# A change to a kernel

A Trainium2 kernel in Tile for eight cores. Each change is traced through the code before it is run; then its result is given, and at the end why.

## The inputs

From the reference program:

~~~python
kernel_name = 'mk_macaron_d1_jaxref_r4_3e321f'
_drawn_inputs = setup_float32
def setup_float32(seed: int=0):
    np.random.seed(seed)
    _w = jnp.asarray
    def _L0_attn_setup():
        import jax, jax.numpy as jnp
        import numpy as np
        D_MODEL = 256
        N_HEADS = 16
        K_TOP = 64
        D_HEAD = D_MODEL // N_HEADS
        key = jax.random.key(0)
        ks = jax.random.split(key, 9)
        B, L = (8, 1024)
        bound = 1.0 / np.sqrt(D_MODEL)
        lin = lambda k: jax.random.uniform(k, (D_MODEL, D_MODEL), jnp.float32, -bound, bound)
        vec = lambda k: jax.random.uniform(k, (D_MODEL,), jnp.float32, -bound, bound)
        return {'query': jax.random.normal(ks[0], (B, L, D_MODEL), jnp.float32), 'Wq': lin(ks[1]), 'bq': vec(ks[2]), 'Wk': lin(ks[3]), 'bk': vec(ks[4]), 'Wv': lin(ks[5]), 'bv': vec(ks[6]), 'Wo': lin(ks[7]), 'bo': vec(ks[8])}
    _L0_attn_in = _L0_attn_setup()
    def _L0_ffn_setup():
        import jax, jax.numpy as jnp
        import numpy as np
        B, S, H, E = (2, 2048, 256, 8)
        SCALE = 0.5
        key = jax.random.key(0)
        k1, k2 = jax.random.split(key)
        x = jax.random.normal(k1, (B, S, H), dtype=jnp.float32)
        gate_w = jax.random.normal(k2, (E, H), dtype=jnp.float32) * 0.02
        coeff = SCALE * (1.0 + 0.05 * jnp.arange(E, dtype=jnp.float32))
        expert_w = coeff[:, None, None] * jnp.eye(H, dtype=jnp.float32)
        return {'x': x, 'gate_w': gate_w, 'expert_w': expert_w}
    _L0_ffn_in = _L0_ffn_setup()
    _d = {'L0_attn_query': _L0_attn_in['query'], 'L0_attn_Wq': _L0_attn_in['Wq'], 'L0_attn_bq': _L0_attn_in['bq'], 'L0_attn_Wk': _L0_attn_in['Wk'], 'L0_attn_bk': _L0_attn_in['bk'], 'L0_attn_Wv': _L0_attn_in['Wv'], 'L0_attn_bv': _L0_attn_in['bv'], 'L0_attn_Wo': _L0_attn_in['Wo'], 'L0_attn_bo': _L0_attn_in['bo'], 'L0_ffn_gate_w': _L0_ffn_in['gate_w'], 'L0_ffn_expert_w': _L0_ffn_in['expert_w']}
    _x0 = _d['L0_attn_query']
    _d['L0_attn_query'] = jax.random.normal(jax.random.fold_in(jax.random.key(0), 1), (16, 1024, 256), dtype=_x0.dtype)
    del _x0
    return _d
def setup_float32(seed=0):
    import zlib
    import numpy as np
    out = dict(_drawn_inputs(seed))
    spreads = {}
    factors = {'L0_attn_Wq': 5.775,
     'L0_attn_bq': 7.62,
     'L0_attn_Wk': 8.0,
     'L0_attn_bk': 8.0,
     'L0_attn_Wv': 8.0,
     'L0_attn_bv': 7.388,
     'L0_attn_Wo': 4.629,
     'L0_attn_bo': 2.874}
    for name, (base, spread) in spreads.items():
        noise = np.random.default_rng([zlib.crc32(name.encode()), seed]).standard_normal(out[name].shape)
        drawn = base * np.exp(spread * noise) if base else spread * noise
        out[name] = jnp.asarray(drawn.astype(out[name].dtype))
    for name, factor in factors.items():
        out[name] = (out[name] * factor).astype(out[name].dtype)
    return out
def setup_inputs():
    return {k: jnp.asarray(v).astype(jnp.bfloat16) for k, v in setup_float32(0).items()}
~~~

## The kernel

This version passes the check below.

~~~python
import numpy as np
import concourse.bass as bass
import concourse.tile as tile
from concourse import mybir
from concourse.libnrt import (
    PhysicalAddress,
    get_dma_mask_from_physical,
    logical_to_physical_core_id,
)
F32 = mybir.dt.float32
F16 = mybir.dt.float16
BF16 = mybir.dt.bfloat16
ALU = mybir.AluOpType
ACTF = mybir.ActivationFunctionType
AX = mybir.AxisListType
P = 128
L = 1024
D = 256
E = 8
NS = 8
NF = 258
TOPK = 64
QS = 1.0 / 256.0
BIG = 1.0e30
def input_shard_spec():
    return {"L0_attn_query": (("core_a", "core_b", "hbm"), None, None)}
def _tokens():
    p = np.arange(P)
    tok = np.zeros((4, P), np.int64)
    for j in range(2):
        tok[j] = 2 * p + j
        tok[2 + j] = 512 - tok[j]
    tok[2, 0] = 256
    return tok
def _constants():
    tok = _tokens()
    two_pi = 2.0 * np.pi / L
    fe = 2 * np.arange(257)
    fo = 2 * np.arange(256) + 1
    fw = np.zeros((P, 4, 2, NF))
    for j in range(2):
        n = tok[j]
        fw[:, 0, j, :257] = np.cos(two_pi * np.outer(n, fe))
        fw[:, 1, j, :256] = np.cos(two_pi * np.outer(n, fo))
        fw[:, 2, j, :257] = -np.sin(two_pi * np.outer(n, fe))
        fw[:, 3, j, :256] = -np.sin(two_pi * np.outer(n, fo))
        for i in range(4):
            c = 257 - i % 2
            fw[:, i, j, c] = fw[:, i, j, :c].sum(1) / 513.0
    alt = np.where(np.arange(256) % 2 == 0, 1.0, -1.0)
    fw[0, :, 0] = 0.0
    fw[0, 0, 0, 0:257:2] = 1.0
    fw[0, 0, 0, 257] = 129.0 / 513.0
    fw[0, 3, 0, :256] = -0.5 * alt
    xr = np.zeros((3, NF))
    xr[0, 1:257:2] = 1.0
    xr[0, 257] = 128.0 / 513.0
    xr[1, :256] = 1.0
    xr[1, 256] = 256.0 / 513.0
    xr[2, :256] = 0.5 * alt
    fw = fw.reshape(P, 8, NF)
    fwl = fw[:, 0:4] - fw[:, 0:4].astype(np.float16).astype(np.float64)
    iv = np.zeros((P, 8, 4 * P))
    ivx = np.zeros((P, 2, P))
    tt = tok.reshape(-1)
    for c in range(8):
        g = c % 4
        f = 2 * (128 * (g % 2) + np.arange(P)) + (1 if g >= 2 else 0)
        ang = two_pi * np.outer(f, tt)
        if c < 4:
            iv[:, c] = np.where(f == 0, 1.0, 2.0)[:, None] * np.cos(ang)
            if g >= 2:
                iv[:, c, 0] = 0.0
                ivx[:, g - 2, 0] = 2.0
        else:
            iv[:, c] = -2.0 * np.sin(ang)
    iv = np.concatenate([iv.reshape(P, -1), ivx.reshape(P, -1)], axis=1)
    gs = np.zeros((P, 2, 2, 64))
    ex = np.zeros((P, 2, 2, P))
    for m in range(2):
        for par in range(2):
            for c in range(P):
                r = par * 32 + 8 * m + c // 16
                gs[c, m, par, r] = 1.0
                ex[r, m, par, c] = 1.0
    ident = np.eye(P)
    flip = ident[::-1]
    flip0 = np.zeros((P, P))
    for p in range(P):
        flip0[(P - p) % P, p] = 1.0
    small = np.concatenate([ident, flip, flip0, gs.reshape(P, -1), ex.reshape(P, -1)], axis=1)
    fwc = np.concatenate([fw.reshape(P, -1), fwl.reshape(P, -1)], axis=1)
    sw = np.zeros((64, 132))
    for r in range(32):
        sw[32 + r, 128 + r // 8] = 1.0
    for r in range(64):
        sw[r, (r + 32) % 64] = 1.0
        sw[r, 64 + r] = 1.0
        sw[r, 64 + (r + 32) % 64] = 1.0
    rs = np.zeros((32, E + 4 * P))
    for r in range(32):
        rs[r, r % E] = 1.0
        rs[r, E + (r // E) * P:E + (r // E + 1) * P] = 1.0
    return rs.astype(np.float16), fwc.astype(np.float16), small.astype(np.float16), iv.astype(np.float16), sw.astype(np.float32), xr.reshape(1, -1).astype(np.float16)
def kernel(tc: tile.TileContext, ins: dict, outs: list) -> None:
    nc = tc.nc
    x = ins["L0_attn_query"]
    out = outs[0]
    rs_np, fw_np, small_np, iv_np, sw_np, xr_np = _constants()
    fw_d = nc.inline_tensor(fw_np, name="c_fw")
    xr_d = nc.inline_tensor(xr_np, name="c_xr")
    rs_d = nc.inline_tensor(rs_np, name="c_rs")
    small_d = nc.inline_tensor(small_np, name="c_small")
    iv_d = nc.inline_tensor(iv_np, name="c_iv")
    sw_d = nc.inline_tensor(sw_np, name="c_sw")
    NSM = small_np.shape[1]
    from contextlib import ExitStack
    with ExitStack() as es:
        ec = es.enter_context
        cp = ec(tc.tile_pool(name="consts", bufs=1))
        dp = ec(tc.tile_pool(name="dram", bufs=2, space=bass.MemoryType.DRAM))
        wk = ec(tc.tile_pool(name="work", bufs=2))
        w1 = ec(tc.tile_pool(name="work1", bufs=1))
        sm = ec(tc.tile_pool(name="small", bufs=3))
        pT = ec(tc.tile_pool(name="pT", bufs=1, space=bass.MemoryType.PSUM))
        pF = ec(tc.tile_pool(name="pF", bufs=2, space=bass.MemoryType.PSUM))
        pA = ec(tc.tile_pool(name="pA", bufs=2, space=bass.MemoryType.PSUM))
        pS = ec(tc.tile_pool(name="pS", bufs=1, space=bass.MemoryType.PSUM))
        nc.scalar.preload_act_table_set("natural_log_exp_and_others")
        small = cp.tile([P, NSM], F16, name="smallc")
        C0 = 3 * P
        C1 = C0 + 256 + 512
        C2 = 8 * NF
        fwt = w1.tile([P, 12 * NF], F16, tag="fwb", name="fwt")
        ident = small[:, 0:P]
        flip = small[:, P:2 * P]
        flip0 = small[:, 2 * P:C0]
        gs = small[:, C0:C0 + 256].rearrange("p (m q r) -> p m q r", m=2, q=2)
        ex = small[:, C0 + 256:C1].rearrange("p (m q r) -> p m q r", m=2, q=2)
        fw = fwt[:, 0:C2].rearrange("p (a f) -> p a f", f=NF)
        fwl = fwt[:, C2:12 * NF].rearrange("p (a f) -> p a f", f=NF)
        xin, xraw = [], []
        for b in range(2):
            xin.append(wk.tile([P, NS, D], BF16, tag="xa", bufs=4, name=f"xin{b}"))
            xraw.append(cp.tile([P, 4, D], BF16, name=f"xraw{b}"))
        def load_x(b):
            q = x[b, :, :].rearrange("(h q p i) c -> p q h (i c)", h=2, q=2, i=2)
            nc.sync.dma_start(out=xin[b][:].rearrange("p (h t) c -> p h (t c)", h=2)[:, :, 0:2 * D], in_=q[:, 0])
            nc.scalar.dma_start(out=xraw[b][:].rearrange("p (h i) c -> p h (i c)", h=2), in_=q[:, 1])
        gw = cp.tile([E, D], BF16, name="gw")
        nc.sync.dma_start(out=gw[:], in_=ins["L0_ffn_gate_w"][:, :])
        nc.scalar.dma_start(out=small[:, 0:C0], in_=small_d[:, 0:C0])
        load_x(0)
        rsel = cp.tile([32, E + 4 * P], F16, name="rsel")
        nc.sync.dma_start(out=rsel[:], in_=rs_d[:, :])
        wld = w1.tile([P, E, 2, D], BF16, tag="xn", name="wld")
        sw = cp.tile([64, 132], F32, name="sw")
        nc.sync.dma_start(out=sw[:], in_=sw_d[:, :])
        for q in range(2):
            nc.sync.dma_start(out=wld[:, q * 4:q * 4 + 4], in_=ins["L0_ffn_expert_w"][q * 4:q * 4 + 4, :, :].rearrange("e (t p) h -> p e t h", p=P))
        load_x(1)
        wq = {}
        for nm in ("q", "k", "v", "o"):
            wq[nm] = cp.tile([P, 2, D], BF16, name=f"w{nm}")
        brow = cp.tile([P, 4, D], BF16, name="brow")
        ivt = w1.tile([P, 34 * P], F16, tag="ivb", name="iv")
        iv = ivt[:, 0:32 * P].rearrange("p (c n) -> p c n", c=8)
        ivx = ivt[:, 32 * P:34 * P].rearrange("p (c n) -> p c n", c=2)
        nc.gpsimd.memset(brow[:], 0.0)
        xrow = cp.tile([P, 3, NF], F16, name="xrow")
        nc.gpsimd.memset(xrow[:], 0.0)
        def late_loads(md):
            nc.sync.dma_start(out=fwt[:], in_=fw_d[:, :])
            nc.sync.dma_start(out=xrow[0:1].rearrange("p a f -> p (a f)"), in_=xr_d[:, :])
            for nm in ("q", "k", "v", "o"):
                nc.sync.dma_start(out=wq[nm][:], in_=ins[f"L0_attn_W{nm}"][:, :].rearrange("(k p) c -> p k c", p=P))
            for i, nm in enumerate(("q", "k", "v", "o")):
                nc.sync.dma_start(out=brow[0:1, i, :], in_=ins[f"L0_attn_b{nm}"][:].rearrange("(a c) -> a c", a=1))
            nc.sync.dma_start(out=small[:, C0:C1], in_=small_d[:, C0:C1])
            nc.sync.dma_start(out=ivt[:], in_=iv_d[:, :])
        epst = cp.tile([P, 4], F32, name="epst")
        nc.gpsimd.memset(epst[:], -0.5)
        tiny = cp.tile([P, 1], F32, name="tiny")
        nc.gpsimd.memset(tiny[:], 1e-30)
        epsv = cp.tile([P, 1], F32, name="epsv")
        nc.gpsimd.memset(epsv[:], 1e-5)
        ewt = cp.tile([P, E], F32, name="ewt")
        for e in range(E):
            nc.gpsimd.memset(ewt[:, e:e + 1], float(E - e))
        sel = cp.tile([P, 72], BF16, name="sel")
        nc.gpsimd.memset(sel[:], 0.0)
        nc.gpsimd.memset(sel[:, 39:71].rearrange("p (s e) -> p s e", e=E)[:, :, 0:1], 1.0)
        ohTs = []
        for i in range(4):
            t = cp.tile([P, P], F16, name=f"ohT{i}")
            nc.gpsimd.memset(t[64:P, :], 0.0)
            ohTs.append(t)
        sblk = cp.tile([P, 4, D], F16, name="sblk")
        nc.gpsimd.memset(sblk[64:P], 0.0)
        bpat = cp.tile([P, 2, 2], BF16, name="bpat")
        nc.gpsimd.memset(bpat[:], 0.0)
        nc.gpsimd.memset(bpat[0:1, 0, 0:1], 1024.0)
        bm = cp.tile([P, 2], F16, name="bm")
        nc.gpsimd.memset(bm[:], 0.0)
        nc.gpsimd.memset(bm[0:1, 0:1], 1024.0 / 513.0)
        opat = cp.tile([P, P], BF16, name="opat")
        nc.gpsimd.memset(opat[:], 0.0)
        nc.gpsimd.memset(opat[0:1, 0:1], 1024.0)
        e0 = cp.tile([P, P], F16, name="e0")
        nc.gpsimd.memset(e0[:], 0.0)
        nc.gpsimd.memset(e0[0:1, 0:1], 1.0)
        flipn = cp.tile([P, P], F16, name="flipn")
        nc.vector.tensor_copy(flipn[:], flip0)
        nc.gpsimd.memset(flipn[0:1, :], 0.0)
        identb = cp.tile([P, P], BF16, name="identb")
        nc.vector.tensor_copy(identb[:], ident)
        gmean = cp.tile([E, 1], F32, name="gmean")
        nc.vector.tensor_reduce(gmean[:], gw[:], axis=AX.X, op=ALU.add)
        nc.vector.tensor_scalar_mul(gmean[:], gmean[:], -1.0 / D)
        gc = w1.tile([E, D], F32, tag="en", bufs=2, name="gc")
        nc.vector.tensor_scalar(gc[:], gw[:], gmean[:], None, ALU.add)
        gh = w1.tile([E, 2, D], BF16, tag="sc", bufs=2, name="gh")
        nc.vector.tensor_copy(gh[:, 0, :], gc[:])
        nc.vector.tensor_tensor(gh[:, 1, :], gc[:], gh[:, 0, :], ALU.subtract)
        G1 = E + 1
        gt = cp.tile([P, 2, 2, G1], BF16, name="gt")
        nc.gpsimd.memset(gt[:, :, 0, E:G1], 1.0 / D)
        nc.gpsimd.memset(gt[:, :, 1, E:G1], 0.0)
        ptg = pT.tile([P, 2, 2, E], BF16, tag="pt")
        for k in range(2):
            for v in range(2):
                nc.tensor.transpose(ptg[:, k, v, :], gh[:, v, k * P:(k + 1) * P], identb[0:E, 0:E])
        nc.vector.tensor_copy(gt[:, :, :, 0:E], ptg[:])
        wt = cp.tile([P, 2, E, D], BF16, name="wt")
        def prep_w():
            for e in range(E):
                pt = pF.tile([P, 2, 2, P], BF16, tag="py", name="pwt")
                for t in range(2):
                    for k in range(2):
                        nc.tensor.transpose(pt[:, k, t, :], wld[:, e, t, k * P:(k + 1) * P], identb[:])
                src = pt[:].rearrange("p k t c -> p k (t c)")
                if e % 2 == 0:
                    nc.scalar.copy(wt[:, :, e, :], src)
                else:
                    nc.vector.tensor_copy(wt[:, :, e, :], src)
        def prep_w2():
            pws = pS.tile([64, D], F32, tag="ps")
            for e in range(E):
                for k in range(2):
                    nc.tensor.matmul(pws[:], lhsT=sel[:, 7 - e:71 - e], rhs=wt[:, k, e, :],
                                     start=(e == 0 and k == 0), stop=(e == E - 1 and k == 1))
            for s in range(4):
                nc.vector.tensor_scalar(sblk[0:64, s, :], pws[:], sw[:, 128 + s:129 + s], -1.0, ALU.mult, ALU.mult)
        def norm(dst, src, s0, n, fast):
            st = sm.tile([P, 4, 6], F32, tag="bnst", bufs=4)
            mv = sm.tile([P, 4, 2], F32, tag="bnmv", bufs=4)
            rs = sm.tile([P, 4], F32, tag="rn", bufs=4)
            nb = sm.tile([P, 4], F32, tag="nb", bufs=4)
            for i in range(n):
                nc.vector.bn_stats(st[:, i, :], src[:, s0 + i, :])
                nc.vector.bn_aggr(mv[:, i, :], st[:, i, :])
            nc.scalar.activation(rs[:, 0:n], mv[:, 0:n, 1], ACTF.Ln, bias=epsv[:])
            nc.scalar.activation(rs[:, 0:n], rs[:, 0:n], ACTF.Exp, scale=-0.5)
            nc.vector.scalar_tensor_tensor(nb[:, 0:n], mv[:, 0:n, 0], -1.0, rs[:, 0:n], ALU.mult, ALU.mult)
            for i in range(n):
                if i < n - fast:
                    nc.scalar.activation(dst[:, s0 + i, :], src[:, s0 + i, :], ACTF.Identity, bias=nb[:, i:i + 1], scale=rs[:, i:i + 1])
                else:
                    nc.vector.tensor_scalar(dst[:, s0 + i, :], src[:, s0 + i, :], rs[:, i:i + 1], nb[:, i:i + 1], ALU.mult, ALU.add)
        pTS = [(pT, "pt"), (pS, "ps")]
        MIR = [6, 7, 4, 5]
        nffn = [0]
        def ffn_prep(src, idt, tdt, base, fast=0, early=False):
            xT = wk.tile([P, 2, NS * P], tdt, tag="xT")
            groups, mds, nrs = [], [], []
            for hh in (range(2) if early else ()):
                st = sm.tile([P, 4, 6], F32, tag="bnst", bufs=4)
                mv = sm.tile([P, 4, 2], F32, tag="bnmv", bufs=4)
                for i in range(4):
                    nc.vector.bn_stats(st[:, i, :], src[:, hh * 4 + i, :])
                    nc.vector.bn_aggr(mv[:, i, :], st[:, i, :])
                nrs.append(mv)
            for hh in range(2):
                pt = pT.tile([P, 2, 4 * P], tdt, tag="pt")
                for k in range(2):
                    for s in range(4):
                        nc.tensor.transpose(pt[:, k, s * P:(s + 1) * P], src[:, hh * 4 + s, k * P:(k + 1) * P], idt)
                nc.scalar.copy(xT[:, :, hh * 512:(hh + 1) * 512], pt[:])
                ps = pT.tile([P, 4, G1], F32, tag="pt")
                for s in range(4):
                    o = (hh * 4 + s) * P
                    for k in range(2):
                        for v in range(2):
                            nc.tensor.matmul(ps[:, s, :], lhsT=xT[:, k, o:o + P], rhs=gt[:, k, v, :],
                                             start=(k == 0 and v == 0), stop=(k == 1 and v == 1))
                mx = sm.tile([P, 4, 1], F32, tag="mx")
                oh = sm.tile([P, 4, E], F32, tag="oh")
                oh16 = sm.tile([P, 2, 4, E], F16, tag="oh16")
                nmu = sm.tile([P, 4], F32, tag="nmu", bufs=8)
                nc.vector.tensor_reduce(mx[:], ps[:, :, 0:E], axis=AX.X, op=ALU.max)
                nc.vector.tensor_tensor(oh[:], ps[:, :, 0:E], mx[:].broadcast_to([P, 4, E]), ALU.is_ge)
                nc.vector.tensor_tensor(oh[:], oh[:], ewt[:].unsqueeze(1).broadcast_to([P, 4, E]), ALU.mult)
                nc.vector.tensor_reduce(mx[:], oh[:], axis=AX.X, op=ALU.max)
                nc.vector.tensor_tensor(oh16[:, 0], oh[:], mx[:].broadcast_to([P, 4, E]), ALU.is_equal)
                nc.vector.tensor_tensor(oh16[:, 1], oh16[:, 0], ps[:, :, E:G1].broadcast_to([P, 4, E]), ALU.mult)
                nc.vector.tensor_scalar_mul(nmu[:].unsqueeze(2), ps[:, :, E:G1], -1.0)
                po = pT.tile([8 * E, P], F16, tag="pt")
                nc.tensor.transpose(po[:], oh16[:].rearrange("p v s e -> p (v s e)"), ident)
                ohT = ohTs[nffn[0] % 4]
                nffn[0] += 1
                nc.vector.tensor_copy(ohT[0:64, :], po[:])
                mk = wk.tile([P, 4, E, P], F16, tag="mk", bufs=3)
                if hh < fast:
                    bd = w1.tile([32, E, P], F16, tag="bd")
                    nc.vector.tensor_tensor(bd[:], ohT[0:32, :].unsqueeze(1).broadcast_to([32, E, P]),
                                            rsel[:, 0:E].unsqueeze(2).broadcast_to([32, E, P]), ALU.mult)
                    for s in range(4):
                        pm = pA.tile([P, 2, 512], F32, tag="pa")
                        for h in range(2):
                            nc.tensor.matmul(pm[:, h, :], lhsT=rsel[:, E + s * P:E + (s + 1) * P],
                                             rhs=bd[:, h * 4:h * 4 + 4, :], start=True, stop=True)
                        nc.scalar.copy(mk[:, s], pm[:].rearrange("p h (e n) -> p (h e) n", n=P))
                else:
                    md = dp.tile([4 * E, P], F16, tag="md", bufs=4)
                    mds.append(md)
                    nc.sync.dma_start(out=md[:], in_=ohT[0:4 * E, :])
                    for q in range(2):
                        nc.sync.dma_start(out=mk[:, q * 2:q * 2 + 2].rearrange("p s e n -> p (s e n)"),
                                          in_=md[q * 2 * E:(q + 1) * 2 * E].rearrange("r n -> (r n)").partition_broadcast(P))
                groups.append((ohT, mk, nmu, nrs[hh] if early else None))
            return xT, tdt, src, base, groups, (mds + [None])[0]
        def ffn_slots(st, dst, hh, done=None):
            xT, tdt, src, base, groups, _ = st
            ohT, mk, nmu, mv = groups[hh]
            vs = sm.tile([P, 4], F32, tag="vs", bufs=6)
            rs = sm.tile([P, 4], F32, tag="rs", bufs=6)
            for s in (range(4) if mv is None else ()):
                jk = sm.tile([P, D], F16, tag="jk", bufs=1)
                nc.scalar.activation(jk[:], src[:, hh * 4 + s, :], ACTF.Square, bias=nmu[:, s:s + 1], accum_out=vs[:, s:s + 1])
            if mv is None:
                nc.scalar.activation(rs[:], vs[:], ACTF.Ln, bias=epsv[:], scale=1.0 / D)
            else:
                nc.scalar.activation(rs[:], mv[:, :, 1], ACTF.Ln, bias=epsv[:])
            nc.scalar.activation(rs[:], rs[:], ACTF.Exp, scale=-0.5)
            hr = sm.tile([P, 4], F32, tag="hr", bufs=6)
            hs = sm.tile([P, 4], F32, tag="hs", bufs=6)
            hb = sm.tile([P, 4], F32, tag="hb", bufs=6)
            nc.vector.tensor_scalar_mul(hr[:], rs[:], 0.5)
            nc.vector.tensor_scalar(hs[:], rs[:], 0.5, 1.0, ALU.mult, ALU.add)
            nc.vector.scalar_tensor_tensor(hb[:], nmu[:], 0.5, rs[:], ALU.mult, ALU.mult)
            for s in range(4):
                nc.scalar.activation(base[:, hh * 4 + s, :], src[:, hh * 4 + s, :], ACTF.Identity,
                                     bias=hb[:, s:s + 1], scale=hs[:, s:s + 1])
            for s in range(4):
                if s % 2 == 0:
                    py = pF.tile([P, 2, D], F32, tag="py")
                o = (hh * 4 + s) * P
                xm = wk.tile([P, 2, E, P], tdt, tag="xm", bufs=3)
                for k in range(2):
                    nc.vector.tensor_tensor(xm[:, k], xT[:, k, o:o + P].unsqueeze(1).broadcast_to([P, E, P]), mk[:, s], ALU.mult)
                for k in range(2):
                    for e in range(E):
                        nc.tensor.matmul(py[:, s % 2], lhsT=xm[:, k, e, :], rhs=wt[:, k, e, :],
                                         start=(k == 0 and e == 0), stop=False)
                nc.tensor.matmul(py[:, s % 2], lhsT=ohT[:], rhs=sblk[:, s, :], start=False, stop=True)
                for q in ((s - 1, s) if s % 2 else ()):
                    nc.vector.scalar_tensor_tensor(dst[:, hh * 4 + q, :], py[:, q % 2], hr[:, q:q + 1],
                                                   base[:, hh * 4 + q, :], ALU.mult, ALU.add)
                if done and s % 2:
                    done(s // 2)
                yield
        def ffn_mm(st, dst, hh, done=None):
            for _ in ffn_slots(st, dst, hh, done):
                pass
        def ffn_all(st, dst, done):
            for hh in range(2):
                yield from ffn_slots(st, dst, hh, done and (lambda h: done(hh, h)))
        def step(gen, n):
            for _ in range(n):
                next(gen, None)
        def after(gen, n, *marks):
            with ExitStack() as ms:
                for ins in marks:
                    ms.enter_context(tc.issue_after(ins.ins))
                for _ in range(n):
                    next(gen)
        def mirror(pf, src, c0=None):
            nc.tensor.matmul(pf[:, 0, :], lhsT=(flip0 if c0 is None else flipn[:]), rhs=src(0), start=True, stop=c0 is None)
            if c0 is not None:
                nc.tensor.matmul(pf[:, 0, :], lhsT=e0[:], rhs=c0, start=False, stop=True)
            nc.tensor.matmul(pf[:, 1, :], lhsT=flip, rhs=src(1), start=True, stop=True)
        def attn(b, x1, x2, at_):
            xn = w1.tile([P, NS, D], F32, tag="xn")
            S32 = w1.tile([P, 4, D], F32, tag="S32")
            E32 = [w1.tile([P, 2, D], F32, tag=f"qs{h}", name=f"E32_{h}") for h in range(2)]
            S = w1.tile([P, 4, D], F16, tag="S")
            Sl = w1.tile([P, 4, D], F16, tag="Sl")
            XY = w1.tile([P, 4, D], F16, tag="XY")
            Dl = w1.tile([P, 4, D], F16, tag="Dl")
            D32 = w1.tile([P, D], F32, tag="D32")
            D0 = w1.tile([P, 2, D], F16, tag="D0")
            A_, B_, C_, D_ = (xn[:, i:i + 2] for i in (0, 2, 4, 6))
            norm(xn, x1, 0, 4, 0)
            yield
            norm(xn, x1, 4, 2, 0)
            nc.vector.tensor_tensor(S32[:, 2:4], B_, C_, ALU.add)
            nc.gpsimd.tensor_tensor(XY[:, 2:4], C_, B_, ALU.subtract)
            norm(xn, x1, 6, 2, 2)
            nc.vector.tensor_tensor(S32[:, 0:2], A_, D_, ALU.add)
            for h, op in ((0, ALU.add), (1, ALU.subtract)):
                nc.vector.tensor_tensor(E32[h][:], S32[:, 0:2], S32[:, 2:4], op)
                nc.scalar.copy(S[:, 2 * h:2 * h + 2], E32[h][:])
            nc.gpsimd.tensor_tensor(XY[:, 0:2], A_, D_, ALU.subtract)
            for h in range(2):
                nc.vector.tensor_tensor(Sl[:, 2 * h:2 * h + 2], E32[h][:], S[:, 2 * h:2 * h + 2], ALU.subtract)
            for h, op in ((0, ALU.add), (1, ALU.subtract)):
                nc.gpsimd.tensor_tensor(Dl[:, 2 * h:2 * h + 2], XY[:, 0:2], XY[:, 2:4], op)
            nc.gpsimd.tensor_tensor(D32[:], xn[:, 0, :], xn[:, 6, :], ALU.subtract)
            nc.scalar.copy(D0[:, 0], D32[:])
            nc.gpsimd.tensor_tensor(D0[:, 1], D32[:], D0[:, 0], ALU.subtract)
            yield
            FT, FL = [], []
            for m in range(2):
                ft = w1.tile([P, 2, 2, NF], F16, tag=f"ft{m}")
                fl = w1.tile([P, 2, NF], F16, tag=f"fl{m}")
                cs = slice(m * P, (m + 1) * P)
                for ri in range(2):
                    pa = pA.tile([P, 2, 512], F32, tag="pa")
                    for par in range(2):
                        mms = []
                        for j in range(2):
                            a, t = (ri * 2 + par) * 2 + j, par * 2 + j
                            if ri == 1:
                                mms.append((Dl[:, t, cs], fw[:, a, :]))
                            else:
                                mms.append((S[:, t, cs], fw[:, a, :]))
                                mms.append((S[:, t, cs], fwl[:, a, :]))
                        if ri == 0:
                            for j in range(2):
                                mms.append((Sl[:, par * 2 + j, cs], fw[:, par * 2 + j, :]))
                            for l in ((S[:, 2, cs], Sl[:, 2, cs]) if par == 0 else (D0[:, 0, cs], D0[:, 1, cs])):
                                mms.append((l, xrow[:, par, :]))
                        elif par == 1:
                            mms.append((Dl[:, 0, cs], xrow[:, 2, :]))
                        for i, (l, r) in enumerate(mms):
                            at_["spectrum"] = nc.tensor.matmul(pa[:, par, 0:NF], lhsT=l, rhs=r, start=(i == 0), stop=(i == len(mms) - 1))
                    nc.scalar.copy(ft[:, ri], pa[:, :, 0:NF])
                    if ri == 0:
                        nc.vector.tensor_tensor(fl[:], pa[:, :, 0:NF], ft[:, 0], ALU.subtract)
                FT.append(ft)
                FL.append(fl)
            yield
            def proj(w, bi, m, ri):
                pa = pA.tile([P, 2, 512], F32, tag="pa")
                for par in range(2):
                    mms = [(wq[w][:, k, m * P:(m + 1) * P], FT[k][:, ri, par, :]) for k in range(2)]
                    if ri == 0 and w != "v":
                        mms += [(wq[w][:, k, m * P:(m + 1) * P], FL[k][:, par, :]) for k in range(2)]
                    for i, (l, r) in enumerate(mms):
                        at_[w] = nc.tensor.matmul(pa[:, par, 0:NF], lhsT=l, rhs=r, start=(i == 0), stop=(i == len(mms) - 1 and ri == 1))
                    if ri == 0:
                        if par == 0:
                            nc.tensor.matmul(pa[:, 0, 0:2], lhsT=brow[:, bi, m * P:(m + 1) * P], rhs=bpat[:, 0, :],
                                             start=False, stop=True)
                        else:
                            nc.tensor.matmul(pa[:, 1, 256:258], lhsT=brow[:, bi, m * P:(m + 1) * P], rhs=bm[:, 0:2],
                                             start=False, stop=True)
                return pa
            Qs, qre, qim, mags, prods = [], [], [], [], []
            for m in range(2):
                pr = proj("q", 0, m, 0)
                qs = w1.tile([P, 2, NF], F32, tag=f"qs{m}")
                nc.vector.tensor_scalar_mul(qs[:], pr[:, :, 0:NF], QS)
                Qs.append(qs)
                qr = sm.tile([P, 1], F32, tag="qr", bufs=4)
                nc.vector.tensor_copy(qr[:], pr[:, 1, 256:257])
                nc.vector.tensor_tensor(qr[:], pr[:, 0, 257:258], qr[:], ALU.add)
                qre.append(qr)
                sqr = wk.tile([P, 2, NF], F32, tag="sqr")
                nc.scalar.activation(sqr[:], pr[:, :, 0:NF], ACTF.Square, scale=QS)
                pi = proj("q", 0, m, 1)
                sqi = wk.tile([P, 2, NF], F32, tag="sqi", bufs=1)
                nc.scalar.activation(sqi[:], pi[:, :, 0:NF], ACTF.Square, scale=QS)
                qi = sm.tile([P, 1], F32, tag="qi", bufs=4)
                nc.vector.tensor_copy(qi[:], pi[:, 1, 256:257])
                nc.vector.tensor_tensor(qi[:], pi[:, 0, 257:258], qi[:], ALU.add)
                qim.append(qi)
                (nc.gpsimd if m == 0 else nc.vector).tensor_tensor(sqr[:], sqr[:], sqi[:], ALU.add)
                mag = wk.tile([P, 2, NF], F16, tag="mag")
                nc.scalar.activation(sqr[:], sqr[:], ACTF.Ln, bias=tiny[:], scale=64.0)
                nc.scalar.activation(mag[:], sqr[:], ACTF.Exp, scale=0.5)
                mags.append(mag)
            for m in range(2):
                pk = proj("k", 1, m, 0)
                pd = wk.tile([P, 2, NF], F32, tag="pd")
                nc.vector.tensor_tensor(pd[:], pk[:, :, 0:NF], Qs[m][:], ALU.mult)
                prods.append(pd)
            pe_ = pS.tile([64, NF], F32, tag="ps")
            for m in range(2):
                for par in range(2):
                    nc.tensor.matmul(pe_[:], lhsT=gs[:, m, par, :], rhs=mags[m][:, par, :],
                                     start=(m == 0 and par == 0), stop=(m == 1 and par == 1))
            en = w1.tile([64, NF], F32, tag="en", bufs=2)
            nc.vector.tensor_copy(en[:], pe_[:])
            nc.vector.memset(en[0:64, 257:258], -1.0)
            nc.vector.memset(en[32:64, 256:257], -1.0)
            psc = pS.tile([64, NF], F32, tag="ps")
            for m in range(2):
                for par in range(2):
                    nc.tensor.matmul(psc[:], lhsT=gs32[:, m, par, :], rhs=prods[m][:, par, :],
                                     start=(m == 0 and par == 0), stop=(m == 1 and par == 1))
            sc = w1.tile([64, NF], F32, tag="sc", bufs=2)
            nc.scalar.copy(sc[:], psc[:])
            V = []
            for m in range(2):
                pv = proj("v", 2, m, 0)
                v = w1.tile([P, 2, NF], F16, tag=f"v{m}", bufs=2)
                nc.scalar.copy(v[:], pv[:, :, 0:NF])
                V.append(v)
            yield
            vals = sm.tile([64, TOPK], F32, tag="vals")
            cur = en
            for r in range(TOPK // 8):
                at_["max"] = nc.vector.max(vals[:, r * 8:r * 8 + 8], cur[:])
                if r < TOPK // 8 - 1:
                    nxt = wk.tile([64, NF], F32, tag="enw")
                    nc.vector.match_replace(nxt[:], vals[:, r * 8:r * 8 + 8], cur[:], -2.0)
                    cur = nxt
            pw = pS.tile([64, TOPK], F32, tag="ps")
            at_["pw"] = nc.tensor.matmul(pw[:], lhsT=sw[:, 0:64], rhs=vals[:], start=True, stop=True)
            thr = sm.tile([64, 1], F32, tag="thr")
            mr2 = sm.tile([64, TOPK], F32, tag="mr2")
            nc.vector.tensor_tensor(mr2[:], vals[:], rev(pw[:]), ALU.max)
            nc.vector.tensor_reduce(thr[:], mr2[:], axis=AX.X, op=ALU.min)
            nm = w1.tile([P, NF], F16, tag="nm")
            at = w1.tile([P, NF], F16, tag="at")
            nc.gpsimd.memset(nm[64:128, :], 0.0)
            nc.gpsimd.memset(at[64:128, :], 0.0)
            pen = w1.tile([64, NF], F32, tag="pen")
            nc.vector.tensor_scalar(nm[0:64, :], en[:], thr[:], None, ALU.is_lt)
            nc.vector.scalar_tensor_tensor(pen[:], nm[0:64, :], -BIG, sc[:], ALU.mult, ALU.add)
            gm = sm.tile([64, 2], F32, tag="gm")
            nc.vector.tensor_reduce(gm[:, 0:1], pen[:], axis=AX.X, op=ALU.max)
            pg = pS.tile([64, 1], F32, tag="ps")
            at_["pg"] = nc.tensor.matmul(pg[:], lhsT=sw[:, 0:64], rhs=gm[:, 0:1], start=True, stop=True)
            csc = (1.0 / QS) / (16.0 ** 0.5 + 1e-8)
            gb = sm.tile([64, 1], F32, tag="gb")
            nc.vector.tensor_scalar(gb[:], gm[:, 0:1], pg[:], -csc, ALU.max, ALU.mult)
            sr = sm.tile([64, 1], F32, tag="sr")
            nc.scalar.activation(at[0:64, :], pen[:], ACTF.Exp, bias=gb[:], scale=csc, accum_out=sr[:])
            OF, nmq = [], []
            for m in range(2):
                of = w1.tile([P, 2, 2, D], F16, tag=f"of{m}")
                nq = w1.tile([P, 2, D], F16, tag=f"nq{m}")
                pnm = pTS[m][0].tile([P, 2, D], F32, tag=pTS[m][1], name="pnm")
                for par in range(2):
                    nc.tensor.matmul(pnm[:, par], lhsT=ex[:, m, par, :], rhs=nm[:, 0:D], start=True, stop=True)
                nc.vector.tensor_scalar(nq[:], pnm[:], qre[m][:], None, ALU.mult)
                nc.scalar.activation(of[:, 1], pnm[:], ACTF.Copy, scale=qim[m][:])
                nmq.append(nq)
                OF.append(of)
            px = pS.tile([P, 2], F32, tag="ps")
            nx = sm.tile([P, 2], F32, tag="nx", bufs=2)
            for m in range(2):
                nc.tensor.matmul(px[:, m:m + 1], lhsT=ex[:, m, 0, :], rhs=nm[:, D:D + 1], start=True, stop=True)
                nc.vector.tensor_scalar(nx[:, m:m + 1], px[:, m:m + 1], qre[m][:], None, ALU.mult)
            pz = pS.tile([P, 2], F32, tag="ps")
            zi = sm.tile([P, 2], F32, tag="zi", bufs=2)
            for m in range(2):
                at_["pz"] = nc.tensor.matmul(pz[:, m:m + 1], lhsT=ex32[:, m, :], rhs=sr[:], start=True, stop=True)
            nc.vector.reciprocal(zi[:], pz[:])
            yield
            tp = [(pT, "pt"), (pT, "pt") if b == 0 else (pS, "ps")]
            px2 = tp[1][0].tile([P, 2], F32, tag=tp[1][1], name="px2")
            ax = sm.tile([P, 2], F32, tag="ax", bufs=2)
            for m in range(2):
                nc.tensor.matmul(px2[:, m:m + 1], lhsT=ex[:, m, 0, :], rhs=at[:, D:D + 1], start=True, stop=True)
            nc.vector.tensor_tensor(ax[:], px2[:], zi[:], ALU.mult)
            for m in range(2):
                nc.vector.scalar_tensor_tensor(nx[:, m:m + 1], V[m][:, 0, D:D + 1], ax[:, m:m + 1], nx[:, m:m + 1], ALU.mult, ALU.add)
            for m in range(2):
                t1 = wk.tile([P, 2, D], F16, tag="t1")
                pat = tp[m][0].tile([P, 2, D], F32, tag=tp[m][1], name="pat")
                for par in range(2):
                    at_["pat"] = nc.tensor.matmul(pat[:, par], lhsT=ex[:, m, par, :], rhs=at[:, 0:D], start=True, stop=True)
                nc.vector.scalar_tensor_tensor(t1[:], pat[:], zi[:, m:m + 1], V[m][:, :, 0:D], ALU.mult, ALU.mult)
                of = OF[m]
                nc.vector.tensor_tensor(of[:, 0], t1[:], nmq[m][:], ALU.add)
                oo = w1.tile([P, P], F16, tag=f"oo{m}")
                nc.vector.tensor_copy(oo[:], of[:, 0, 0, 0:P])
                nc.vector.tensor_tensor(oo[:, 0:1], of[:, 0, 0, 0:1], nx[:, m:m + 1], ALU.subtract)
                nc.vector.tensor_tensor(of[:, 0, 0, 0:1], of[:, 0, 0, 0:1], nx[:, m:m + 1], ALU.add)
                OF[m] = (of, oo)
            Z = w1.tile([P, 9, D], F16, tag="Z")
            for cs in (((0, 8), (1, 2), (3, 4), (5, 6), (7,)) if b == 0 else ((0, 8, 1, 2), (3, 4, 5, 6), (7,))):
                if b == 0:
                    pz2 = pF.tile([P, 2, D], F32, tag="py", name="pz2")
                else:
                    pz2 = pA.tile([P, 4, D], F32, tag="pa", name="pz2")
                for i, c in enumerate(cs):
                    ri, par, hf = c // 4, (c % 4) // 2, c % 2
                    for k in range(2):
                        l = OF[k][1][:] if c == 8 else OF[k][0][:, ri, par, hf * P:(hf + 1) * P]
                        at_["pz2"] = nc.tensor.matmul(pz2[:, i, :], lhsT=l, rhs=wq["o"][:, k, :],
                                         start=(k == 0), stop=(k == 1 and c % 8 != 0))
                    if c % 8 == 0:
                        nc.tensor.matmul(pz2[:, i, :], lhsT=opat[:], rhs=brow[:, 3, :], start=False, stop=True)
                if cs[0] == 0:
                    nc.scalar.activation(Z[:, 0, :], pz2[:, 0, :], ACTF.Copy, scale=1.0 / 1024.0)
                    nc.scalar.activation(Z[:, 8, :], pz2[:, 1, :], ACTF.Copy, scale=1.0 / 1024.0)
                    if len(cs) > 2:
                        nc.scalar.activation(Z[:, 1:3, :], pz2[:, 2:4, :], ACTF.Copy, scale=1.0 / 1024.0)
                else:
                    nc.scalar.activation(Z[:, cs[0]:cs[-1] + 1, :], pz2[:, 0:len(cs), :], ACTF.Copy, scale=1.0 / 1024.0)
            yield
            x2f = w1.tile([P, 4, D], F16, tag="x2f")
            for sp in range(2):
                if b == 0:
                    py = [pF.tile([P, 2, D], F32, tag="py", name=f"py{h}") for h in (1, 0)][::-1]
                else:
                    py2 = pA.tile([P, 2, 2, D], F32, tag="pa", name="py2")
                    py = [py2[:, h] for h in range(2)]
                for i in range(2):
                    s = sp * 2 + i
                    sl = slice(s * P, (s + 1) * P)
                    mo = [(iv[:, c, sl], Z[:, c, :]) for c in range(4, 8)]
                    if s == 0:
                        mo += [(ivx[:, c, :], Z[:, 2 + c, :]) for c in range(2)]
                    me = [(iv[:, c, sl], Z[:, 8 if (c == 0 and s % 2) else c, :]) for c in range(4)]
                    for h, mms in ((1, mo), (0, me)):
                        for n, (l, r) in enumerate(mms):
                            at_["py"] = nc.tensor.matmul(py[h][:, i, :], lhsT=l, rhs=r, start=(n == 0), stop=(n == len(mms) - 1))
                od = wk.tile([P, 2, D], F32, tag="od")
                nc.scalar.copy(od[:], py[1][:, :, :])
                lh = w1.tile([P, 2, 2, D], F32, tag="S32")
                lo, hi = sp * 2, MIR[sp * 2]
                nc.vector.tensor_tensor(lh[:, 0], x1[:, lo:lo + 2], od[:], ALU.add)
                nc.gpsimd.tensor_tensor(lh[:, 1], x1[:, hi:hi + 2], od[:], ALU.subtract)
                nat = [x2[:, 0:2], x2f[:, 2:4]] if sp == 0 else [x2f[:, 0:2], x2[:, 4:6]]
                nc.vector.tensor_tensor(nat[0], py[0][:, :, :], lh[:, 0], ALU.add)
                nc.vector.tensor_tensor(nat[1], py[0][:, :, :], lh[:, 1], ALU.add)
            for h in (1, 0):
                pf = tp[h][0].tile([P, 2, D], F32, tag=tp[h][1], name="pf")
                mirror(pf, lambda i: x2f[:, h * 2 + i, :], x2[:, 4, :] if h == 1 else None)
                if h == 1:
                    nc.scalar.copy(x2[0:1, 4, :], x2f[0:1, 2, :])
                for i in range(2):
                    nc.scalar.copy(x2[:, 2 + h * 4 + i, :], pf[:, i, :])
            yield
        x1s, x2s, x3s = [], [], []
        for b in range(2):
            x1s.append(wk.tile([P, NS, D], F32, tag="x1", name=f"x1_{b}"))
            x2s.append(wk.tile([P, NS, D], F16, tag="xa", bufs=4, name=f"x2_{b}"))
        for b in range(2):
            x3s.append(wk.tile([P, NS, D], BF16, tag="xa", bufs=4, name=f"x3_{b}"))
        pid = nc.sync.partition_id()
        is0 = pid == 0
        RB = ["xn", "fwb", "xn", "fwb", "ivb", "xn", "fwb", "ivb"]
        def finish2(b, g, h):
            n = g * 2 + h
            rb = w1.tile([P, 7, 2 * D], BF16, tag=RB[4 * b + n], name=f"rb{b}_{n}")
            x3 = x3s[b][:, n * 2:n * 2 + 2, :].rearrange("p i c -> p (i c)")
            gather(tc, nc, x3, rb[:], lambda r: rb[:, r - 1, :])
            oa = out[:, :, :]
            off = oa.offset + b * L * D + n * 256 * D
            nc.sync.dma_start(out=bass.AP(oa.tensor, off, [[2 * D, P], [1, 2 * D]]), in_=x3, cond=is0)
            nc.sync.dma_start(out=bass.AP(oa.tensor, off + 2 * L * D, [[2 * D, P], [2 * L * D, 7], [1, 2 * D]]),
                              in_=rb[:], cond=is0)
        def flips(b):
            pf = pA.tile([P, 2, 2, D], F32, tag="pa")
            for h in range(2):
                mirror(pf[:, h], lambda i: xraw[b][:, h * 2 + i, :], xin[b][:, 4, :] if h == 1 else None)
            nc.scalar.copy(xin[b][0:1, 4, :], xraw[b][0:1, 2, :])
            for h in range(2):
                nc.scalar.copy(xin[b][:, 2 + h * 4:4 + h * 4, :], pf[:, h])
        flips(0)
        pa_ = ffn_prep(xin[0], identb[:], BF16, x1s[0], fast=1, early=True)
        prep_w()
        flips(1)
        pb_ = ffn_prep(xin[1], identb[:], BF16, x1s[1])
        late_loads(None)
        prep_w2()
        gs32 = cp.tile([P, 2, 2, 64], F32, name="gs32")
        nc.gpsimd.tensor_copy(gs32[:], gs)
        ex32 = cp.tile([64, 2, P], F32, name="ex32")
        nc.gpsimd.tensor_tensor(ex32[:], ex[0:64, :, 0, :], ex[0:64, :, 1, :], ALU.add)
        atA, atB = {}, {}
        A = attn(0, x1s[0], x2s[0], atA)
        B = attn(1, x1s[1], x2s[1], atB)
        ffn_mm(pa_, x1s[0], 0)
        next(A)
        ffn_mm(pa_, x1s[0], 1)
        next(A)
        fb = ffn_all(pb_, x1s[1], None)
        step(fb, 4)
        next(A)
        step(fb, 4)
        next(A)
        next(A)
        next(B)
        step(fb, 9)
        next(B)
        next(B)
        next(B)
        with tc.high_priority(300):
            next(A)
        with tc.high_priority(300):
            next(A)
        pa_ = ffn_prep(x2s[0], ident, F16, x1s[0])
        next(B)
        next(B)
        next(B)
        pb_ = ffn_prep(x2s[1], ident, F16, x1s[1])
        fa = ffn_all(pa_, x3s[0], lambda g, h: finish2(0, g, h))
        step(fa, 8)
        step(fa, 9)
        for g in range(2):
            ffn_mm(pb_, x3s[1], g, lambda h: finish2(1, g, h))
def rev(ap):
    st, n = ap.ap[-1]
    return bass.AP(ap.tensor, ap.offset + st * (n - 1), [list(a) for a in ap.ap[:-1]] + [[-st, n]])
def gather(tc, nc, x3, rb, slot):
    with tc.collective(replica_groups=[list(range(8))], shared_outs=[rb], sems=1, alternate_barrier_sems=True) as cc:
        (recv,) = cc.sems
        masks = {}
        for arm in tc.SwitchCoreId([mybir.EngineType.Pool], n=128):
            lg = arm.logical
            r = lg % 8
            phys = [logical_to_physical_core_id(lg - r + q, arm.node_id_4, trn_type="TRN2") for q in range(8)]
            m = [get_dma_mask_from_physical(phys[q], phys[0]) for q in range(8)]
            if r == 0:
                inc = sum(bin(m[q]).count("1") for q in range(1, 8))
                cc.wait_entry_barrier(synchronizes=[rb])
                cc.wait_inc(recv, inc, acquire=[rb])
            else:
                pa = PhysicalAddress.from_phys(phys[0])
                cc.remote_dma(slot(r), x3, remote_sem=recv, pid=pa.pnc, routing_id=pa.rid, dma_engine_mask=m[r])
~~~

## The check

Each version is built for the chip and then run in the instruction-level simulator with its race detector on. The run must end, and the outputs must be finite and agree with the reference within bounds. A version can fail by a data race, a semaphore race, a deadlock, NaN or inf, wrong values, a read of memory that it has not written, or a refusal by the build. The simulator fills memory that was never written with NaN and refuses most reads of bytes that still belong to an earlier tile. Tile gives a tile its slot at its first write; tiles of one tag take their slots in the order in which the code first writes them, while other ready work may be reordered; a deadlock over slots is found when the kernel is built.

## Change 1, to the kernel above

~~~diff
--- before.py
+++ after.py
@@ -613,8 +613,7 @@
                 else:
                     nc.scalar.activation(Z[:, cs[0]:cs[-1] + 1, :], pz2[:, 0:len(cs), :], ACTF.Copy, scale=1.0 / 1024.0)
             yield
-            x2f = w1.tile([P, 4, D], F16, tag="x2f")
-            for sp in range(2):
+            for sp in (1, 0):
                 if b == 0:
                     py = [pF.tile([P, 2, D], F32, tag="py", name=f"py{h}") for h in (1, 0)][::-1]
                 else:
@@ -636,16 +635,9 @@
                 lo, hi = sp * 2, MIR[sp * 2]
                 nc.vector.tensor_tensor(lh[:, 0], x1[:, lo:lo + 2], od[:], ALU.add)
                 nc.gpsimd.tensor_tensor(lh[:, 1], x1[:, hi:hi + 2], od[:], ALU.subtract)
-                nat = [x2[:, 0:2], x2f[:, 2:4]] if sp == 0 else [x2f[:, 0:2], x2[:, 4:6]]
+                nat = [x2[:, 6:8], rev1(x2[:, 4:6])] if sp == 0 else [rev1(x2[:, 2:4]), x2[:, 0:2]]
                 nc.vector.tensor_tensor(nat[0], py[0][:, :, :], lh[:, 0], ALU.add)
                 nc.vector.tensor_tensor(nat[1], py[0][:, :, :], lh[:, 1], ALU.add)
-            for h in (1, 0):
-                pf = tp[h][0].tile([P, 2, D], F32, tag=tp[h][1], name="pf")
-                mirror(pf, lambda i: x2f[:, h * 2 + i, :], x2[:, 4, :] if h == 1 else None)
-                if h == 1:
-                    nc.scalar.copy(x2[0:1, 4, :], x2f[0:1, 2, :])
-                for i in range(2):
-                    nc.scalar.copy(x2[:, 2 + h * 4 + i, :], pf[:, i, :])
             yield
         x1s, x2s, x3s = [], [], []
         for b in range(2):
@@ -662,10 +654,20 @@
             x3 = x3s[b][:, n * 2:n * 2 + 2, :].rearrange("p i c -> p (i c)")
             gather(tc, nc, x3, rb[:], lambda r: rb[:, r - 1, :])
             oa = out[:, :, :]
-            off = oa.offset + b * L * D + n * 256 * D
-            nc.sync.dma_start(out=bass.AP(oa.tensor, off, [[2 * D, P], [1, 2 * D]]), in_=x3, cond=is0)
-            nc.sync.dma_start(out=bass.AP(oa.tensor, off + 2 * L * D, [[2 * D, P], [2 * L * D, 7], [1, 2 * D]]),
-                              in_=rb[:], cond=is0)
+            own = x3s[b][:, n * 2:n * 2 + 2, :]
+            off = oa.offset + b * L * D
+            t0, r0, dr = [(514, 513, 255), (257, 256, 255), (769, 512, 511), (0, 0, 0)][n]
+            lo = 1 if n < 3 else 0
+            for src, c, first in ((own.unsqueeze(1), 1, 0), (rb[:].rearrange("p r (i c) -> p r i c", i=2), 7, 1)):
+                o = off + first * 2 * L * D
+                rows = src[lo:P].rearrange("p r i c -> p r (i c)")
+                if n in (1, 2):
+                    nc.sync.dma_start(out=bass.AP(oa.tensor, o + (t0 + 2 * 126) * D, [[-2 * D, P - 1], [2 * L * D, c], [1, 2 * D]]), in_=rows)
+                else:
+                    nc.sync.dma_start(out=bass.AP(oa.tensor, o + t0 * D, [[2 * D, P - lo], [2 * L * D, c], [1, 2 * D]]), in_=rows, cond=is0)
+                for i in (range(2) if lo else ()):
+                    nc.sync.dma_start(out=bass.AP(oa.tensor, o + (r0 + (1 - i) * dr) * D, [[2 * L * D, c], [1, D]]),
+                                      in_=src[0:1, :, i, :], cond=is0)
         def flips(b):
             pf = pA.tile([P, 2, 2, D], F32, tag="pa")
             for h in range(2):
@@ -716,6 +718,11 @@
         step(fa, 9)
         for g in range(2):
             ffn_mm(pb_, x3s[1], g, lambda h: finish2(1, g, h))
+def rev1(ap, k=1):
+    d = [list(a) for a in ap.ap]
+    st, n = d[k]
+    d[k] = [-st, n]
+    return bass.AP(ap.tensor, ap.offset + st * (n - 1), d)
 def rev(ap):
     st, n = ap.ap[-1]
     return bass.AP(ap.tensor, ap.offset + st * (n - 1), [list(a) for a in ap.ap[:-1]] + [[-st, n]])
~~~

### Trace

1. The hunks, in order.
 - Hunk 1 drops `x2f` (tag "x2f" in `w1`) and runs `for sp in (1, 0)`.
 - Hunk 2 changes `nat`, the destinations of two VectorE adds, to slices of `x2`, two of them through `rev1`. It removes the closing `mirror` calls, their "pt"/"ps" tiles named `pf`, and the ScalarE copies.
 - Hunk 3 replaces the two stores of `finish2` by stores that undo a token order: table `(t0, r0, dr)`, DRAM steps `[-2 * D, P - 1]`, and row-0 stores. One store has no `cond`.
 - Hunk 4 adds `rev1`.

2. Which token sits in which slot of `x1`? `load_x` and `flips` give these:
 - slot 0: 2p; slot 1: 2p+1
 - slot 2: 512-2p (p=0: 256); slot 3: 511-2p
 - slot 4: 512+2p (p=0: 768, from `xraw[b][0:1, 2, :]`); slot 5: 513+2p
 - slot 6: 1024-2p (p=0: 512, through `e0`); slot 7: 1023-2p

 `MIR = [6, 7, 4, 5]` pairs 0 with 6, 1 with 7, 2 with 4 and 3 with 5.

3. Is `x2` written in full? The first trip is sp=1, with lo=2 and hi=4. `nat[0] = rev1(x2[:, 2:4])` puts token slot 2 into `x2` slot 3 and token slot 3 into `x2` slot 2. `nat[1] = x2[:, 0:2]` takes token slots 4 and 5. The last trip is sp=0, with lo=0 and hi=6. `x2[:, 6:8]` takes token slots 0 and 1, and `rev1(x2[:, 4:6])` puts token slot 6 into slot 5 and token slot 7 into slot 4. The trips cover all eight slots on all 128 partitions, so `ffn_prep(x2s[0], ...)` reads nothing unwritten from `x2`.

4. Is `rev1` legal as a VectorE output? For `x2[:, 4:6]` the dims are partition, [256, 2], [1, 256]. `d[1]` becomes [-256, 2] and the offset grows by 256, which starts at slot 5 and steps back to slot 4. Dim 0 is untouched, and the Trainium skill's SBUF page takes partitions from dim 0 alone, later dims being element steps. Each add still has one PSUM input, `py[0]`, and one SBUF input, `lh`. Closed.

5. Do slots or waits suffer from the removed block? `tp` is still used by `px2` and `pat`, "py", "pa" and "S32" keep one use per trip, and the closing `yield` stays. The code removed was the only reader of `x2f`. Space falls by 4*256*2 = 2048 bytes a partition. `flipn`, `e0` and `mirror` still serve `flips`. Closed.

6. Does the FFN care about token order? It normalises, routes and multiplies each token separately, and `finish2` takes slots 2n and 2n+1. Only the addresses of the stores must undo the order.

7. The table, by hand.
 - n=0: p=1 goes to 514, which is 512+2. p=127 goes to 514+252 = 766, which is 512+254. Row 0 gives i=0: 513+255 = 768, and i=1: 513.
 - n=1: slots 2 and 3 hold 511-2p and 512-2p. p=1 goes to 257+252 = 509 and the next token, 510. p=127 goes to 257 and 258. Row 0 gives 256+255 = 511 and 256.
 - n=2: p=1 goes to 769+252 = 1021 and p=127 to 769. Row 0 gives 512+511 = 1023 and 512.
 - n=3: lo=0 and t0=0, so p goes to 2p and 2p+1.

 The 1024 tokens are covered once. The `rb` form adds `2 * L * D` for each rank, as before. On core 0 the values are right.

8. Are the shapes consistent? `rows` is [127, c, 512] against a three-dim DRAM pattern of 127, c, 512. A row-0 source is [1, c, 256] against a DRAM pattern [c, 256]: equal counts but one dim fewer. Whether the builder asks for equal rank is not in the printed lines, nor whether it takes a DRAM step of -512 elements in a DMA. Both stay as minor possibilities of a refusal.

9. Which cores run each store? In the old code both carried `cond=is0`, with `is0 = pid == 0`. The new `else` store and the row-0 stores keep it. The store for n in (1, 2) is `...[1, 2 * D]]), in_=rows)` with no `cond`, so all eight cores execute it. Is that harmless on cores 1 to 7? For `own`, the source is `x3`, written locally by `ffn_slots`, so the read is good. For the second trip of the `src` loop, the source is `rb[1:128]`.

10. Who writes `rb` on core 3, say? In `gather`, the arm `r == 0` only waits, and the other arms run `cc.remote_dma(slot(r), x3, remote_sem=recv, pid=pa.pnc, routing_id=pa.rid, ...)` with `pa = PhysicalAddress.from_phys(phys[0])`. Every remote write lands in core 0's SBUF. No line writes `rb` in the SBUF of cores 1 to 7, and no `recv` wait runs there either. The old `cond=is0` was what kept those cores from reading it.

11. What lies in those bytes at the first such read? It is b=0, n=1: `RB[1]` is "fwb", whose earlier tile `fwt` is 12*258*2 = 6192 bytes a partition. `rb` is 7*512*2 = 7168 bytes. On cores 1 to 7 the first 6192 bytes are left from `fwt`, and the other 976 were never written through this tag. n=2 then reads "xn", left from the attention tile. The check refuses a read of an earlier tile's bytes, and the unwritten tail holds NaN.

12. Could a shared `out` make this a DRAM race first? Every core would then write `own` and `rb` to the same addresses. However, the gather to core 0 exists to bring every core's rows to the one core that stores them, and the printed lines do not show `out` as shared between cores. If it is shared, a race is the alternative; the bad source read does not depend on it.

13. Weighing. The order, the table and the reversed writes are sound. The missing `cond` makes seven cores read `rb` bytes that nothing wrote there, on every schedule. A refusal over the DMA's negative step or the rank difference would come earlier but is uncertain, and a race over `out` depends on unseen placement. The forecast is a refused read of stale or unwritten `rb` on a core other than 0, first at b=0, n=1.

Verdict before the run: it reads memory that it has not written, or goes out of bounds (chance of passing: 8 in 100).

### Result

The version was refused by the build.

~~~text
ValueError: I-2413: neuron-cc cannot compile the DMA traced at kernel.py:733. Its destination access pattern on out is [[-512, 127], [1, 512]] ([step, count] in elements, after Bass reshaped it to match the other side), starting at element 130304. Dim 0 has a step of -512, and only a later dim may step backwards through DRAM. Issue one DMA for each step of dim 0, or copy in forward order and reorder afterwards (a matmul with a flipped identity reverses the partitions of finite values).
~~~

## Trying a fix

The build refuses the first `own` store of `finish2` at b=0, n=1. With `t0 = 257`, its start is (257 + 252) * 256 = 130304, and `[-2 * D, P - 1]` gives `[-512, 127]` in dim 0; the c=1 dim is gone from the printed pattern. The message allows a backward DRAM step only in a later dim, but the SBUF partitions need dim 0. n=2 and both `rb` stores have the same slip. A repair can supply ascending partitions. Flipping `x3` before `gather` cures the local and remote rows together, while `attn` stays free of `x2f`. The special row moves to partition 127; partitions 0 to 126 then hold tokens 257+2p and 769+2p with their successors. Step 9's missing `cond=is0` is a second fault: cores 1 to 7 would read `rb` that nobody wrote.

~~~diff
--- before.py
+++ after.py
@@ -653,4 +653,8 @@
             rb = w1.tile([P, 7, 2 * D], BF16, tag=RB[4 * b + n], name=f"rb{b}_{n}")
             x3 = x3s[b][:, n * 2:n * 2 + 2, :].rearrange("p i c -> p (i c)")
+            if n in (1, 2):
+                pr = pS.tile([P, 2 * D], F32, tag="ps", name="pr")
+                nc.tensor.matmul(pr[:], lhsT=flip, rhs=x3, start=True, stop=True)
+                nc.scalar.copy(x3, pr[:])
             gather(tc, nc, x3, rb[:], lambda r: rb[:, r - 1, :])
             oa = out[:, :, :]
@@ -658,15 +662,14 @@
             off = oa.offset + b * L * D
             t0, r0, dr = [(514, 513, 255), (257, 256, 255), (769, 512, 511), (0, 0, 0)][n]
-            lo = 1 if n < 3 else 0
+            lo = 1 if n == 0 else 0
+            hi = P - 1 if n in (1, 2) else P
+            e = hi % P
             for src, c, first in ((own.unsqueeze(1), 1, 0), (rb[:].rearrange("p r (i c) -> p r i c", i=2), 7, 1)):
                 o = off + first * 2 * L * D
-                rows = src[lo:P].rearrange("p r i c -> p r (i c)")
-                if n in (1, 2):
-                    nc.sync.dma_start(out=bass.AP(oa.tensor, o + (t0 + 2 * 126) * D, [[-2 * D, P - 1], [2 * L * D, c], [1, 2 * D]]), in_=rows)
-                else:
-                    nc.sync.dma_start(out=bass.AP(oa.tensor, o + t0 * D, [[2 * D, P - lo], [2 * L * D, c], [1, 2 * D]]), in_=rows, cond=is0)
-                for i in (range(2) if lo else ()):
+                rows = src[lo:hi].rearrange("p r i c -> p r (i c)")
+                nc.sync.dma_start(out=bass.AP(oa.tensor, o + t0 * D, [[2 * D, hi - lo], [2 * L * D, c], [1, 2 * D]]), in_=rows, cond=is0)
+                for i in (range(2) if n < 3 else ()):
                     nc.sync.dma_start(out=bass.AP(oa.tensor, o + (r0 + (1 - i) * dr) * D, [[2 * L * D, c], [1, D]]),
-                                      in_=src[0:1, :, i, :], cond=is0)
+                                      in_=src[e:e + 1, :, i, :], cond=is0)
         def flips(b):
             pf = pA.tile([P, 2, 2, D], F32, tag="pa")
~~~

All DRAM steps are now positive and every store carries `cond=is0`. The flip takes 512 fp32 columns, one 2 KiB bank, in the existing "ps" slot, which attention has finished using; a 0/1 matmul keeps finite BF16 values, and the copy returns them to BF16. Tokens 257 to 510 and 769 to 1022, with 511, 256, 1023 and 512, are each stored once. Remaining risks are the row stores' rank and the `rev1` outputs, which the first run may not have reached. Chance of passing: 82 in 100.

The patched version passed the check.

The run confirms that forward stores after a flip of `x3` build and give right values in the simulator; the patched version was not run on a chip. The patch cures the refusal. It gives up part of the change: two slot pairs per batch again go through a flip matmul and a ScalarE copy, now before `gather`. No run tested `cond=is0` alone, so the stale read that it prevents is unproven.

## Why change 1 failed

The deciding rule comes from the message: only a later dim may step backwards through DRAM. The n=2 store has the same form and would break it too (not run). Before the change, `mirror` reversed the partitions by matmul inside `attn`, so every store of `finish2` stepped forwards by `2 * D`.

The negative step is there because the change no longer reverses the mirrored tokens before the FFN, and left that to the store. The build finds the fault, so no program exists.

The trace in hindsight. Step 8 had the place in hand. It wrote "nor whether it takes a DRAM step of -512 elements in a DMA", and left this among the "minor possibilities of a refusal". It did not ask which dim carried the step. The diff prints `-2 * D` as the first pair. Step 4 had closed `rev1` because dim 0 there was untouched, and the same question put to the store shows that dim 0 is the reversed one. The removed `mirror` call was a further hint: it had done that reversal by matmul.

Step 8's other doubt, the rank of the row-0 stores, came to nothing: the patched version keeps their DRAM pattern and passed.

Step 13 granted that a refusal would come earlier, yet ranked it below the missing `cond`.

Steps 9 to 11 rest on a real omission, `in_=rows)` without `cond=is0`. Step 10 is wrong on the waits: `cc.wait_inc` executes nothing in its arm. It only declares a count that later accesses of `rb` wait for, and after the join an access waits on every core for the largest count of the arms, to which the join pads the others. A read of `rb` on cores 1 to 7 would therefore wait too, but the padded count brings no data into `rb`. The stale read on cores 1 to 7 that they derive was not run. The patched version does not have it: every store there carries `cond=is0`. The token arithmetic of steps 2, 3 and 7 recounts correctly, and so do the byte counts of step 11. Step 5 miscounts the tag "py": for `b == 0` each trip makes two tiles of it, not one. The number is the same before and after the change, so nothing turns on it.

To carry over. When a change hands a partition reversal over to a store, write out the DMA's DRAM pattern and see whether the negative step falls in dim 0, which the build's message refuses. Settle such a question of what the build accepts before ranking faults that only a run can meet.
